# A change to a kernel

A Trainium2 kernel in raw Bass. Each change is traced through the code before it is run; then its result is given, and at the end why.

## The inputs

From the reference program:

~~~python
kernel_name = 'mk_gnn_ffn_d4_gnn_r32_202eb6'
~~~

The reference program's inputs, by name, type and shape:

~~~text
x: float32 [3125, 256]
src: int32 [50000]
dst: int32 [50000]
L0_gnn_W: float32 [256, 256]
L0_gnn_att_src: float32 [4, 64]
L0_gnn_att_dst: float32 [4, 64]
L0_gnn_bias: float32 [256]
L0_ffn_router_w: float32 [8, 256]
L0_ffn_w1: float32 [8, 256, 256]
L0_ffn_b1: float32 [8, 256]
L0_ffn_w2: float32 [8, 256, 256]
L0_ffn_b2: float32 [8, 256]
L1_gnn_W1: float32 [256, 256]
L1_gnn_a1_src: float32 [4, 64]
L1_gnn_a1_dst: float32 [4, 64]
L1_gnn_W2: float32 [256, 256]
L1_gnn_a2_src: float32 [1, 256]
L1_gnn_a2_dst: float32 [1, 256]
L1_ffn_U_i: float32 [256, 256]
L1_ffn_V_i: float32 [256, 256]
L1_ffn_b_i: float32 [256]
L1_ffn_U_f: float32 [256, 256]
L1_ffn_V_f: float32 [256, 256]
L1_ffn_b_f: float32 [256]
L1_ffn_U_c: float32 [256, 256]
L1_ffn_V_c: float32 [256, 256]
L1_ffn_b_c: float32 [256]
L1_ffn_U_o: float32 [256, 256]
L1_ffn_V_o: float32 [256, 256]
L1_ffn_b_o: float32 [256]
L2_gnn_W1: float32 [256, 256]
L2_gnn_b1: float32 [256]
L2_gnn_W2: float32 [256, 256]
L2_gnn_b2: float32 [256]
L2_gnn_W3: float32 [256, 256]
L2_gnn_b3: float32 [256]
L2_ffn_Wr: float32 [256, 8]
L2_ffn_br: float32 [8]
L2_ffn_ln_g: float32 [8, 256]
L2_ffn_ln_b: float32 [8, 256]
L2_ffn_W1: float32 [8, 256, 1024]
L2_ffn_b1: float32 [8, 1024]
L2_ffn_W2: float32 [8, 1024, 256]
L2_ffn_b2: float32 [8, 256]
L3_gnn_W: float32 [256, 256]
L3_ffn_Wg: float32 [256, 8]
L3_ffn_bg: float32 [8]
L3_ffn_W1: float32 [8, 256, 512]
L3_ffn_b1: float32 [8, 512]
L3_ffn_W2: float32 [8, 512, 256]
L3_ffn_b2: float32 [8, 256]
~~~

## The kernel

This version passes the check below. Parts that the changes do not touch are left out, as marked.

~~~python
import concourse.bass as bass
from concourse import mybir
from contextlib import ExitStack, contextmanager
N, E, D = 3125, 50000, 256
P, T = 125, 25
HUGE = 1.0e30
CAP = 3.0e38
TOL = 2.0 ** -18
EPS = 1e-5
W, FOLD, ROWE = 17, 782, 3070
SLOTS = 56
ROWS, LINE, LIST = 4 * W, 32 * 5, 96 * 5
# ... lines 13 to 18 left out
class Sig:
    def __init__(self, sem):
        self.sem, self.count, self.base = sem, 0, 0
    def by(self, k=1, times=1):
        self.count += k * times
        return self.sem, k
    def at(self, n):
        return self.sem, self.base + n
    def now(self):
        return self.sem, self.count
class Bodies:
    def __init__(self, block):
        self.block, self.given = block, set()
    def body(self, name, of, fn):
        self.given.add(name)
        return of(fn)
    def tensor(self, fn):
        return self.body("tensor", self.block.tensor, fn)
    def vector(self, fn):
        return self.body("vector", self.block.vector, fn)
    def scalar(self, fn):
        return self.body("scalar", self.block.scalar, fn)
    def gpsimd(self, fn):
        return self.body("gpsimd", self.block.gpsimd, fn)
    def sync(self, fn):
        return self.body("sync", self.block.sync, fn)
    def fill(self):
        for name, of in (("tensor", self.tensor), ("vector", self.vector), ("scalar", self.scalar),
                         ("gpsimd", self.gpsimd), ("sync", self.sync)):
            if name not in self.given:
                of(lambda e: e.nop())
class Core:
    def __init__(self, nc, a):
        self.nc, self.a = nc, a
        self.signals, self.spare, self.tensors, self.way = {}, {}, 0, "main"
    def sig(self, name, kind=""):
        key = self.way + kind, name
        if key not in self.signals:
            spare = self.spare.setdefault(self.way + kind, [])
            self.signals[key] = spare.pop() if spare else Sig(self.nc.alloc_semaphore(f"{self.way}{kind}_{name}"))
        s = self.signals[key]
        s.base = s.count
        return s
    def over(self):
        for kind in ("", "_soft", "_token"):
            for key in [x for x in self.signals if x[0] == self.way + kind]:
                self.spare.setdefault(self.way + kind, []).append(self.signals.pop(key))
    def token(self, name):
        return self.sig(name, "_token")
    def softs(self, name, n):
        return [self.sig(f"{name}{i}", "_soft") for i in range(n)]
    @contextmanager
    def block(self):
        with self.nc.Block() as block:
            bodies = Bodies(block)
            yield bodies
            bodies.fill()
    def sigs(self, name, n):
        return [self.sig(f"{name}{i}") for i in range(n)]
    def sb(self, ctx, shape, dt=f32):
        self.tensors += 1
        return ctx.enter_context(self.nc.sbuf_tensor(f"sb{self.tensors}", shape, dt))
    def bank(self, i, n=512, rows=128):
        return self.PS[0:rows, i, 0:n]
def broadcast_row(ap, parts):
    return ap.unsqueeze(0).broadcast_to([parts, ap.shape[0]])
def two_starts(e, out, src, sig):
    for lo, hi in ((0, 112), (112, P)):
        e.dma_start(out[lo:hi], src[lo:hi]).then_inc(*sig.by(16))
def indirect(ap):
    return bass.IndirectOffsetOnAxis(ap, 0)
def iota(e, out, pattern, base=0, up=0):
    return e.iota(out, pattern, base=base, channel_multiplier=up, allow_small_or_imprecise_dtypes=True)
class LayerNorm:
    def __init__(self, k, ctx, src, dst, tag="ln", loaded=None):
        self.loaded = loaded
        self.src, self.dst, self.k = src, dst, k
        self.st, self.mv, self.rs = k.sb(ctx, [P, T, 6]), k.sb(ctx, [P, T, 2]), k.sb(ctx, [P, T, 2])
        self.stats, self.root, self.normed = k.sig(tag + "_stats"), k.sig(tag + "_root"), k.sig(tag + "_normed")
    def vector(self, e):
        for t in range(T):
            if self.loaded is not None and t % 5 == 0:
# ... lines 101 to 113 left out
    def scalar(self, e):
        e.wait_ge(*self.stats.at(2))
        e.activation(self.rs[:, :, 0], self.mv[:, :, 1], ACT.Sqrt,
                     bias=self.k.epsc[0:P, :]).then_inc(*self.root.by())
# ... lines 118 to 126 left out
    def scalar_tile(self, e, t):
        e.wait_ge(*self.stats.at(3 * t + 2))
        e.activation(self.rs[:, t, 0:1], self.mv[:, t, 1:2], ACT.Sqrt,
                     bias=self.k.epsc[0:P, :]).then_inc(*self.root.by())
class Transposed:
# ... lines 132 to 135 left out
    def tensor(self, e):
        k = self.k
        for n in range(14):
            g, h = n // 2, n % 2
            if self.normed is not None:
# ... lines 141 to 189 left out
class SmallGemm:
# ... lines 191 to 193 left out
    def tensor(self, e):
        k, n = self.k, self.n
        self.turned.wait(e, 6)
        if self.free is not None:
# ... lines 198 to 215 left out
class EdgeTable:
    def __init__(self, k, c):
# ... lines 218 to 222 left out
        self.over = [k.sb(c, [P, 400]) for _ in range(3)]
# ... lines 224 to 294 left out
    def vector_first(self, e):
        vs, rec, sf, over = self.vs, self.rec, self.sf, self.over
# ... lines 297 to 317 left out
        for x in range(3):
            e.tensor_scalar(over[x][:, :], sf[:, :], float(FOLD * (x + 1)), None, ALU.is_ge).then_inc(*vs.by())
        for x in range(3):
            e.wait_ge(*vs.now())
            e.scalar_tensor_tensor(sf[:, :], over[x][:, :], -float(FOLD), sf[:, :], ALU.mult,
# ... lines 323 to 326 left out
        e.tensor_scalar(sf[:, :], over[0][:, :], 63.0, 1.0, ALU.mult, ALU.add).then_inc(*vs.by())
        e.wait_ge(*vs.now())
        e.scalar_tensor_tensor(sf[:, :], over[1][:, :], 4032.0, sf[:, :], ALU.mult, ALU.add).then_inc(*vs.by())
        e.wait_ge(*vs.now())
        e.scalar_tensor_tensor(rec[:, :, 2], over[2][:, :], 258048.0, sf[:, :], ALU.mult,
                               ALU.add).then_inc(*self.rec_set.by())
    def vector_second(self, e):
        vs, over = self.vs, self.over
# ... lines 335 to 345 left out
        e.tensor_tensor(over[0][:, :], self.next1[:, :], self.de[:, :], ALU.is_lt)
        e.tensor_tensor(over[1][:, :], self.next63[:, :], self.de[:, :], ALU.is_equal).then_inc(*vs.by())
        e.wait_ge(*vs.now())
        for x in range(2):
            e.tensor_reduce(self.bad[:, x:x + 1], over[x][:, :], AX.X, ALU.max).then_inc(*self.tallied.by())
# ... lines 351 to 381 left out
class Adjacency:
# ... lines 383 to 437 left out
    def scalar_fields(self, e, t):
# ... lines 439 to 451 left out
        e.activation(self.mask[:, :], self.A[:, 0:N], ACT.Relu, bias=self.huge[:, 0:1],
# ... lines 453 to 499 left out
def inverse_roots(k):
    nc = k.nc
    with ExitStack() as ctx:
        tmp = k.sb(ctx, [P, T, 3])
        vs, summed, rooted = k.sig("vstep"), k.sig("deg_ready"), k.sig("deg_rooted")
        with k.block() as block:
            @block.vector
            def _(e):
                e.tensor_scalar(tmp[:, :, 0], k.deg[:, :], 1.0, None, ALU.add)
                e.tensor_scalar(tmp[:, :, 1], k.deg[:, :], 1.0, None, ALU.max)
                e.tensor_scalar(tmp[:, :, 2], k.deg[:, :], 0.0, None, ALU.is_gt).then_inc(*summed.by())
                e.wait_ge(*rooted.at(1))
                e.reciprocal(k.dis0[:, :], tmp[:, :, 0])
                e.reciprocal(tmp[:, :, 1], tmp[:, :, 1]).then_inc(*vs.by())
                e.wait_ge(*vs.now())
                e.tensor_tensor(k.dis1[:, :], tmp[:, :, 1], tmp[:, :, 2], ALU.mult)
            @block.scalar
            def _(e):
                e.wait_ge(*summed.at(1))
                e.activation(tmp[:, :, 0:2], tmp[:, :, 0:2], ACT.Sqrt).then_inc(*rooted.by())
class Heads:
    def __init__(self, k, ctx, turned, WT, WN, AB, H, C, HA, SD):
        self.k, self.turned, self.H, self.C, self.HA, self.SD = k, turned, H, C, HA, SD
# ... lines 523 to 534 left out
    def ones(self):
        return self.HA[:, :, 0:self.terms].rearrange("p t (h c) -> p t h c", c=self.C + 1)
# ... lines 537 to 567 left out
    def scalar(self, e):
        k = self.k
        e.wait_ge(*self.ones_set.at(1))
        for i, ts in enumerate(PAIRS):
# ... lines 572 to 576 left out
            e.activation(self.HA[:, ts[0]:ts[0] + n, self.terms:self.terms + 2 * self.H],
                         k.PS[0:P, b:b + n, D:self.n], ACT.Copy).then_inc(*self.out.by())
    def vector(self, e):
        e.wait_ge(*self.out.at(13))
        e.tensor_copy(self.SD[:, :, :], self.HA[:, :, self.terms:self.terms + 2 * self.H]).then_inc(
            *self.terms_out.by())
class ToTable:
    def __init__(self, k, heads):
        self.k, self.heads, self.out = k, heads, k.sig("table_out")
    def sync(self, e):
        h = self.heads
        rows = self.k.HR.rearrange("(t p) c -> p t c", p=P)
        for i0, i1 in ((0, 4), (4, 7), (7, 10), (10, 12), (12, 13)):
            t0, t1 = 2 * i0, min(2 * i1, T)
            e.wait_ge(*h.out.at(i1))
            two_starts(e, rows[:, t0:t1, :], h.HA[:, t0:t1, 0:h.terms + h.H], self.out)
    def sync_end(self, e):
        e.wait_ge(*self.out.now())
def by_edges(k, HA, SD, loops, close, odd):
    nc = k.nc
    with ExitStack() as ctx:
# ... lines 598 to 633 left out
        close.signals(k)
        with k.block() as block:
# ... lines 636 to 693 left out
            def _(e):
# ... lines 695 to 703 left out
                def maxima(b):
                    ll, ds = k.PS[0:P, 4, 0:LIST].rearrange("p (e c) -> p e c", c=5), dms[b % 2]
                    d, s4 = SD[:, b, 4:8], SD[:, b, 0:4]
# ... lines 707 to 795 left out
                def sums(b):
                    s = k.PS[0:P, 6, 0:260].rearrange("p (h c) -> p h c", c=65)
                    e.wait_ge(*summed.at(b + 1))
                    if loops:
                        e.wait_ge(*self_exp.at(b + 1))
                        e.tensor_tensor(acc[:, :, :], HA[:, b, 0:260].rearrange("p (h c) -> p h c", c=65),
# ... lines 802 to 809 left out
                    close.vector_first(e, b, acc)
# ... lines 811 to 819 left out
                for i in range(T + 4):
# ... lines 821 to 830 left out
                    if 0 <= i - 3 < T:
                        close.vector_second(e, i - 3)
# ... lines 833 to 846 left out
            def _(e):
                for i in range(T + 4):
# ... lines 849 to 852 left out
                    if 0 <= i - 3 < T:
                        close.scalar(e, i - 3)
# ... lines 855 to 881 left out
            def _(e):
# ... lines 883 to 902 left out
                def turn(u, times, first=False):
                    e.wait_ge(dt_token.sem, 1).then_inc(dt_token.sem, -1)
                    for g in range(5):
                        if g >= 2 or (g == 0 and not first):
# ... lines 907 to 937 left out
                turn(0, 1, first=True)
# ... lines 939 to 960 left out
class CloseFirst:
    def __init__(self, k, ctx, bias):
        self.k, self.bias = k, bias
        self.rec, self.o, self.o2 = (k.sb(ctx, [P, 4, n]) for n in (1, 64, 64))
    def signals(self, k):
        self.vs, self.o_made, self.low_made, self.low_exp = (
            k.sig(s) for s in ("vstep", "o_made", "low_made", "low_exp"))
    def vector_first(self, e, b, acc):
# ... lines 969 to 976 left out
        e.tensor_tensor(o[:, :, :], o[:, :, :], self.bias[:, :].rearrange("p (h c) -> p h c", c=64),
# ... lines 978 to 983 left out
    def vector_second(self, e, b):
        x = self.k.X[:, b, :].rearrange("p (h c) -> p h c", c=64)
        e.wait_ge(*self.low_exp.at(b + 1))
        e.scalar_tensor_tensor(self.o[:, :, :], self.o[:, :, :], 0.0, self.o2[:, :, :], ALU.max,
                               ALU.add).then_inc(*self.vs.by())
        e.wait_ge(*self.vs.now())
        e.scalar_tensor_tensor(x, self.o[:, :, :], -1.0, x, ALU.add, ALU.add).then_inc(*self.vs.by())
class CloseSecond:
    def __init__(self, k, ctx, H1):
        self.H1, self.rec = H1, k.sb(ctx, [P, 4, 1])
    def signals(self, k):
        self.vs = k.sig("vstep")
    def vector_first(self, e, b, acc):
        vs, rec = self.vs, self.rec
        x = self.H1[:, b, :].rearrange("p (h c) -> p h c", c=64)
        e.tensor_scalar(rec[:, :, :], acc[:, :, 64:65], 1e-16, None, ALU.add).then_inc(*vs.by())
        e.wait_ge(*vs.now())
        e.reciprocal(rec[:, :, :], rec[:, :, :]).then_inc(*vs.by())
        e.wait_ge(*vs.now())
        e.tensor_tensor(x, acc[:, :, 0:64], rec[:, :, :].broadcast_to([P, 4, 64]), ALU.mult).then_inc(*vs.by())
        e.wait_ge(*vs.now())
        e.tensor_scalar(x, x, 0.0, None, ALU.max).then_inc(*vs.by())
    def scalar(self, e, b):
        pass
    def vector_second(self, e, b):
        pass
SETS = [range(0, 7), range(7, 13), range(13, 19), range(19, 25)]
class Counts:
    SLOTS = [0, 7, 0, 7]
# ... lines 1013 to 1019 stand in the diff
    def of(self, x, j):
        return self.ADS[:, self.SLOTS[x]:self.SLOTS[x] + len(SETS[x]), j * P:j * P + P]
    def sync(self, e):
        for x in range(2):
            self.load(e, x, self.early)
def dense_attention(k, counts, HA, SD, H1):
    nc = k.nc
    with ExitStack() as ctx:
        M, c1, c2, s2, s8, sc = (k.sb(ctx, [P, T]) for _ in range(6))
        s, d = SD[:, :, 0], SD[:, :, 1]
        flat = H1[:, :, :].rearrange("p t d -> p (t d)")
        SR, R1 = flat[:, 0:N], flat[:, N:2 * N]
        R2 = [k.sb(ctx, [P, 7 * P]) for _ in range(2)]
        negs = [k.sb(ctx, [P, N], bf16) for _ in range(3)]
        work = [k.sb(ctx, [P, 7 * P]) for _ in range(7)]
        rec = k.sb(ctx, [P, 7])
        units = [(x, j) for x in range(4) for j in range(T)]
        rows = [(v, g) for v in range(2) for g in GROUPS]
        halves = [(x, ts) for x in range(4) for ts in (SETS[x][0:4], SETS[x][4:])]
        ads_in, neg_in, neg_used = k.sigs("ads_in", 2), k.sigs("neg_in", 3), k.sig("neg_used")
        vs, terms_set, max_set = k.sig("vstep"), k.sig("terms_set"), k.sig("max_set")
        rows_full, rows_read, half_full, half_read = (
            k.sig(x) for x in ("rows_full", "rows_read", "half_full", "half_read"))
        relued, added, exped, masked = (k.sig(x) for x in ("relued", "added", "exped", "masked"))
        multiplied, sums_read = k.sig("multiplied"), k.sig("tiles_out")
        def span(x):
            return SETS[x][0] * P, len(SETS[x]) * P
        with k.block() as block:
            @block.sync
            def _(e):
# ... lines 1050 to 1056 left out
                counts.load(e, 2, ads_in[0])
                load_masks(range(16, 22))
                e.wait_ge(*masked.at(2 * T))
                counts.load(e, 3, ads_in[1])
                load_masks(range(22, T))
            @block.tensor
            def _(e):
# ... lines 1064 to 1076 left out
                for n, (v, ts) in enumerate(rows):
                    if n >= 8:
                        e.wait_ge(*rows_read.at(n - 7))
                    for x, t in enumerate(ts):
                        m = e.matmul(k.PS[0:P, n % 8, x * P:x * P + P], (sc, c1)[v][:, t:t + 1].broadcast_to([P, P]),
# ... lines 1082 to 1086 left out
                for u, (x, j) in enumerate(units):
# ... lines 1088 to 1092 left out
                    for n in range(len(SETS[x])):
                        if j == 0 and x > 0:
                            e.wait_ge(*sums_read.at(SETS[x - 1][0] + n + 1))
                        m = e.matmul(k.PS[0:P, n, 0:257], work[u % 7][:, n * P:n * P + P], HA[:, j, 0:257],
# ... lines 1097 to 1099 left out
            def _(e):
# ... lines 1101 to 1110 left out
                for u in range(len(units) + 3):
                    if u < len(units):
# ... lines 1113 to 1123 left out
                        e.activation(work[u % 7][:, 0:n], R1[:, lo:lo + n], ACT.Relu,
                                     bias=s8[:, j:j + 1]).then_inc(*relued.by())
                    if u >= 3:
# ... lines 1127 to 1130 left out
                        e.activation(w[:, 0:n], w[:, 0:n], ACT.Exp, bias=s2[:, j:j + 1]).then_inc(*exped.by())
            @block.vector
            def _(e):
# ... lines 1134 to 1138 left out
                def maxima_terms(x):
                    lo, hi = SETS[x][0], SETS[x][-1] + 1
                    m, c, dx = M[:, lo:hi], c2[:, lo:hi], SD[:, lo:hi, 1]
# ... lines 1142 to 1159 left out
                e.tensor_scalar(c1[:, :], d, 0.8, None, ALU.mult)
# ... lines 1161 to 1166 left out
                for u in range(len(units) + 3):
# ... lines 1168 to 1177 left out
                    if u >= 3:
# ... lines 1179 to 1182 left out
                        if u == 3:
                            e.wait_ge(*counts.early.now())
# ... lines 1185 to 1187 left out
                        e.scalar_tensor_tensor(v, v, CAP, counts.of(x, j), ALU.min, ALU.mult).then_inc(*masked.by())
# ... lines 1189 to 1195 left out
class AnyOrder:
    def __init__(self, k, ctx):
        self.k, nc = k, k.nc
        self.step, self.landed, self.slow = k.slow[0], k.slow[1 + k.unlisted % 3], k.slow
        k.unlisted += 1
# ... lines 1201 to 1279 left out
    def attention(self, ctx, H, C, HA, SD, loops, acc):
# ... lines 1281 to 1285 left out
        with k.block() as block:
            @block.vector
            def _(e):
                if loops:
                    e.tensor_copy(M[:, :, :], SD[:, :, 0:H])
# ... lines 1291 to 1324 left out
        d = SD[:, :, H:2 * H]
        with k.block() as block:
            @block.vector
            def _(e):
# ... lines 1329 to 1335 left out
                e.tensor_tensor(own[:, :, :], SD[:, :, 0:H], d, ALU.add).then_inc(step, 1)
# ... lines 1337 to 1352 left out
        with k.block() as block:
            @block.vector
            def _(e):
                for t in range(T):
                    out = acc[:, t, :].rearrange("p (h c) -> p h c", c=wide)
                    if loops:
                        e.tensor_tensor(out, HA[:, t, 0:H * wide].rearrange("p (h c) -> p h c", c=wide), own[:, t, :].unsqueeze(2).broadcast_to([P, H, wide]),
                                        ALU.mult)
                    else:
                        e.memset(out, 0.0)
        self.clear()
        with nc.Fori(0, 400) as i:
            self.chunk(i, True, True)
            with k.block() as block:
                @block.vector
                def _(e):
                    e.tensor_tensor(lg[:, :], self.hg[:, 260:260 + H], self.dm[:, 0:H], ALU.add).then_inc(step, 1)
                    e.wait_ge(step, 1)
                    e.scalar_tensor_tensor(lg[:, :], lg[:, :], 0.2, lg[:, :], ALU.mult, ALU.max).then_inc(step, 1)
                    e.wait_ge(step, 2)
                    e.tensor_tensor(lg[:, :], lg[:, :], self.dm[:, H:2 * H], ALU.subtract)
            with k.block() as block:
                @block.scalar
                def _(e):
                    e.activation(lg[:, :], lg[:, :], ACT.Exp)
            with k.block() as block:
                @block.vector
                def _(e):
                    v = self.hg[:, 0:H * wide].rearrange("p (h c) -> p h c", c=wide)
# ... lines 1382 to 1399 stand in the diff
        def any_order():
            with ExitStack() as c:
                acc = k.sb(c, [P, T, 260])
                slow = AnyOrder(k, c)
                slow.degrees(k.deg)
# ... lines 1405 to 1411 stand in the diff
        def _(e):
            for t in range(T):
                close.vector_first(e, t, acc[:, t, :].rearrange("p (h c) -> p h c", c=65))
                close.vector_second(e, t)
        @block.scalar
        def _(e):
            for t in range(T):
                close.scalar(e, t)
def attention_layer_two(k, SD, H1):
    with ExitStack() as ctx:
        close = CloseSecond(k, ctx, H1)
        def any_order():
            with ExitStack() as c:
                acc = k.sb(c, [P, T, 260])
                slow, none = AnyOrder(k, c), k.sb(c, [P, N], f16)
                slow.attention(c, 4, 64, None, SD, False, acc)
                with k.block() as block:
                    @block.gpsimd
                    def _(e):
                        e.memset(none[:, :], 0.0)
                with k.block() as block:
                    @block.sync
                    def _(e):
                        for x in range(2):
                            for t in SETS[x]:
                                e.dma_start(k.ADJ16[t], none[:, :]).then_inc(slow.landed, 16)
                        e.wait_ge(slow.landed, 16 * 13)
                slow.clear()
                close.signals(k)
                close_all(k, close, acc)
        either(k, lambda: by_edges(k, None, SD, False, close, 1), any_order)
def attention_layer_three(k, counts, HB, SD, H1):
    def any_order():
        with ExitStack() as c:
            flat = counts.flat[:, 0:2 * T * 257].bitcast(f32)
            acc = flat[:, 0:T * 257].rearrange("p (t c) -> p t c", c=257)
            rec, o = k.sb(c, [P, T, 1]), k.sb(c, [P, D])
            slow = AnyOrder(k, c)
            with k.block() as block:
                @block.sync
                def _(e):
                    e.wait_ge(*counts.early.now())
                    rows = k.HR.rearrange("(t p) c -> p t c", p=P)
                    e.dma_start(rows[:, :, 0:257], HB[:, :, 0:257]).then_inc(slow.landed, 16)
                    e.dma_start(rows[:, :, 260:261], SD[:, :, 0:1],
                                allow_slow_non_contiguous=True).then_inc(slow.landed, 16)
                    e.wait_ge(slow.landed, 32)
            slow.clear()
            slow.attention(c, 1, 256, HB, SD, False, acc)
            with k.block() as block:
                @block.vector
                def _(e):
                    e.tensor_scalar(rec[:, :, :], acc[:, :, 256:257], 1e-16, None, ALU.add).then_inc(slow.step, 1)
                    e.wait_ge(slow.step, 1)
                    e.reciprocal(rec[:, :, :], rec[:, :, :]).then_inc(slow.step, 1)
                    for t in range(T):
                        e.wait_ge(slow.step, 2 + 2 * t)
                        e.tensor_tensor(o[:, :], acc[:, t, 0:256], rec[:, t, :].broadcast_to([P, D]),
                                        ALU.mult).then_inc(slow.step, 1)
                        e.wait_ge(slow.step, 3 + 2 * t)
                        e.tensor_tensor(k.X[:, t, :], k.X[:, t, :], o[:, :], ALU.add).then_inc(slow.step, 1)
            slow.clear()
    either(k, lambda: dense_attention(k, counts, HB, SD, H1), any_order)
def gat_stage(k, bias, src, WT, WN, AB, H, C, HA, SD, counts=None):
    first = bias is not None
    nc, a = k.nc, k.a
    with ExitStack() as c:
        XT = k.sb(c, [128, 2, N])
        norm = None
        if src is None:
            XN = k.sb(c, [P, T, D])
            x_in, bias_in = k.sigs("x_in", 5), k.sig("bias_in")
            norm = LayerNorm(k, c, k.X, XN, loaded=x_in if first else None)
            src = XN
        turned = Transposed(k, src, XT, norm.normed if norm else None)
        heads = Heads(k, c, turned, a[WT], a[WN], a[AB], H, C, HA, SD)
        table = ToTable(k, heads) if H == 4 else None
        edges = EdgeTable(k, c) if first else None
        with k.block() as block:
            @block.sync
            def _(e):
                if first:
                    edges.sync(e)
                heads.sync(e)
                if counts:
                    counts.sync(e)
                if first:
# ... lines 1499 to 1502 left out
                    e.dma_start(bias[:, :], broadcast_row(a["L0_gnn_bias"], P)).then_inc(*bias_in.by(16))
                if first:
# ... lines 1505 to 1508 left out
                if first:
# ... lines 1510 to 1512 left out
            def _(e):
                heads.gpsimd(e)
                if first:
# ... lines 1516 to 1519 left out
            def _(e):
                if first:
# ... lines 1522 to 1529 left out
                if first:
# ... lines 1531 to 1542 left out
            def _(e):
                if first:
# ... lines 1545 to 1548 left out
                if first:
                    edges.vector_second(e)
                heads.vector(e)
                if first:
                    edges.vector_third(e)
    k.over()
L, NC = 25, 125
FREE = 9
def recurrence(k):
    nc = k.nc
    with ExitStack() as ctx:
        XG = k.sb(ctx, [128, L, 6, NC])
        HS = k.sb(ctx, [128, L, 2, NC])
        V = k.sb(ctx, [128, 2, 6, 128])
        gate_inputs(k, XG, V)
        k.over()
        state = Sweeps(k, ctx, XG, HS, V)
        state.run(FREE, False)
        more = nc.values_load(state.go_on[0:1, 0:1], min_val=0, max_val=1)
        nc.all_engine_barrier(sem_only=True)
        with nc.If(more == 1):
            with nc.Fori(0, 4):
                some = nc.values_load(state.go_on[0:1, 0:1], min_val=0, max_val=1)
                nc.all_engine_barrier(sem_only=True)
                with nc.If(some == 1):
                    with nc.Fori(0, (NC - FREE) // 4):
                        flag = nc.values_load(state.go_on[0:1, 0:1], min_val=0, max_val=1)
                        nc.all_engine_barrier(sem_only=True)
                        with nc.If(flag == 1):
                            state.run(1, True)
        recurrence_out(k, HS)
    k.over()
# ... lines 1581 to 1710 left out
def gate_inputs(k, XG, V):
    nc, a = k.nc, k.a
    with ExitStack() as c:
        XT = k.sb(c, [128, 2, N])
        U = k.sb(c, [128, 2, 6, 128])
        bg = k.sb(c, [128, 6])
        XN = k.sb(c, [P, T, D])
        norm = LayerNorm(k, c, k.X, XN)
        turned = Transposed(k, XN, XT, norm.normed)
# ... lines 1720 to 1727 left out
        with k.block() as block:
# ... lines 1729 to 1751 left out
            def _(e):
# ... lines 1753 to 1755 left out
                for n in range(0, len(items), 2):
                    out, src, bias = views(n)
                    e.wait_ge(*full.at(n + 1))
                    e.activation(out, src, ACT.Identity, bias=bias).then_inc(*biased[0].by())
            @block.vector
            def _(e):
# ... lines 1762 to 1764 left out
                for n in range(1, len(items), 2):
                    out, src, bias = views(n)
                    e.wait_ge(*full.at(n + 1))
                    e.tensor_scalar(out, src, bias, None, ALU.add).then_inc(*biased[1].by())
def recurrence_out(k, HS):
    nc = k.nc
    with ExitStack() as ctx:
# ... lines 1772 to 1801 left out
class Convolution:
    RING = 8
    def __init__(self, k, ctx, XN, weights, biases, dis, loops):
        self.k, self.weights, self.biases, self.dis, self.loops = k, weights, biases, dis, loops
        self.layers = n = len(weights)
        self.XN, self.HS, self.base = XN, k.sb(ctx, [P, T, D]), None
# ... lines 1808 to 1812 left out
        self.bias = [k.sb(ctx, [P, D]) for _ in biases]
# ... lines 1814 to 1818 left out
        self.norm = LayerNorm(k, ctx, k.X, self.XN)
        self.end = LayerNorm(k, ctx, k.X, self.XN, "end")
        self.ad_in = k.sigs("ad_in", self.RING)
        self.w_in, self.bias_in = k.sigs("w_in", n), k.sigs("bias_in", max(1, len(biases)))
        (self.turned, self.xt_out, self.multiplied, self.hs_out, self.topped, self.based, self.summed, self.finished,
         self.top_made, self.top_turned, self.top_spread, self.scale_made, self.halved, self.rest, self.vs) = (
# ... lines 1825 to 1827 left out
    def sync(self, e):
        for n, w in enumerate(self.weights):
            e.dma_start(self.w[n][:, :, :], w.rearrange("(k p) n -> p k n", p=128)).then_inc(*self.w_in[n].by(16))
        for n, b in enumerate(self.biases):
            e.dma_start(self.bias[n][:, :], broadcast_row(b, P)).then_inc(*self.bias_in[n].by(16))
# ... lines 1833 to 1836 left out
    def tensor_turn(self, e, u):
        k, t = self.k, u % T
        if u < T:
            e.wait_ge(*self.norm.normed.at(t + 1))
            src = self.XN[:, t, :]
# ... lines 1842 to 1866 left out
    def tensor_sums(self, e, v, js):
# ... lines 1868 to 1872 left out
        for j in js:
            if t == 0 and j % 5 == 0:
                e.wait_ge(*self.rest.at(5 * n + j // 5 + 1))
# ... lines 1876 to 1930 left out
    def vector_rows(self, e, u):
# ... lines 1932 to 1935 left out
        if self.loops:
# ... lines 1937 to 1940 left out
            b = e.scalar_tensor_tensor(self.base[:, t, :], self.HS[:, t, :], self.dis[:, t:t + 1], self.bias[n][:, :],
# ... lines 1942 to 1947 left out
    def vector_scale(self, e, n):
# ... lines 1949 to 1967 left out
        for x, t0 in enumerate(range(0, T, 5)):
            e.wait_ge(*self.halved.at(5 * n + x + 1))
            e.scalar_tensor_tensor(self.lo[:, t0:t0 + 5, :], self.HS[:, t0:t0 + 5, :], sc[:, 0:1],
                                   self.hi[:, t0:t0 + 5, :], ALU.mult, ALU.subtract).then_inc(*self.rest.by())
# ... lines 1972 to 2006 left out
class UnlistedConvolution:
# ... lines 2008 to 2010 left out
    def layer(self, W, dis, norm, bias, finish):
        k, HS = self.k, self.HS
        with ExitStack() as c:
# ... lines 2014 to 2017 left out
            with k.block() as block:
                @block.sync
                def _(e):
                    e.dma_start(w[:, :, :], W.rearrange("(k p) n -> p k n", p=128)).then_inc(*w_in.by(16))
                    if bias is not None:
                        e.dma_start(b[:, :], broadcast_row(bias, P)).then_inc(*bias_in.by(16))
# ... lines 2024 to 2044 left out
            k.over()
# ... lines 2046 to 2053 left out
            k.over()
def normalised(k, XN):
    with ExitStack() as c:
        norm = LayerNorm(k, c, k.X, XN)
# ... lines 2058 to 2060 left out
def convolutions(k, XN):
    nc, a = k.nc, k.a
    def listed():
        with ExitStack() as c:
            Convolution(k, c, XN, [a[f"L2_gnn_W{n}"] for n in (1, 2, 3)], [a[f"L2_gnn_b{n}"] for n in (1, 2, 3)], k.dis0,
                        True).run()
    def any_order():
        with ExitStack() as c:
            Y = k.sb(c, [P, T, D])
            conv = UnlistedConvolution(k, c, Y)
            for n in (1, 2, 3):
                def finish(e, ts, s, bias, vs):
                    t0, t1 = ts[0], ts[-1] + 1
                    y, hs = Y[:, t0:t1, :], conv.HS[:, t0:t1, :]
                    e.tensor_tensor(y, s, hs, ALU.add).then_inc(*vs.by())
                    e.wait_ge(*vs.now())
                    e.tensor_tensor(y, y, k.dis0[:, t0:t1].unsqueeze(2).broadcast_to([P, len(ts), D]),
                                    ALU.mult).then_inc(*vs.by())
                    e.wait_ge(*vs.now())
                    e.tensor_tensor(y, y, bias[:, :].unsqueeze(1).broadcast_to([P, len(ts), D]),
                                    ALU.add).then_inc(*vs.by())
                    e.wait_ge(*vs.now())
                    if n < 3:
                        e.tensor_scalar(y, y, 0.0, None, ALU.max).then_inc(*vs.by())
                    else:
                        e.tensor_tensor(k.X[:, t0:t1, :], k.X[:, t0:t1, :], y, ALU.add).then_inc(*vs.by())
                with ExitStack() as c1:
                    norm = LayerNorm(k, c1, k.X, Y) if n == 1 else None
                    conv.layer(a[f"L2_gnn_W{n}"], k.dis0, norm, a[f"L2_gnn_b{n}"], finish)
        normalised(k, XN)
    either(k, listed, any_order)
def last_convolution(k, XN):
    nc, a = k.nc, k.a
    def listed():
        with ExitStack() as c:
            Convolution(k, c, XN, [a["L3_gnn_W"]], [], k.dis1, False).run()
    def any_order():
        with ExitStack() as c:
            Y = k.sb(c, [P, T, D])
            conv, o = UnlistedConvolution(k, c, Y), k.sb(c, [P, 2, D])
            def finish(e, ts, s, bias, vs):
                t0, t1, y = ts[0], ts[-1] + 1, o[:, 0:len(ts), :]
                e.wait_ge(*vs.now())
                e.tensor_tensor(y, s, k.dis1[:, t0:t1].unsqueeze(2).broadcast_to([P, len(ts), D]),
                                ALU.mult).then_inc(*vs.by())
                e.wait_ge(*vs.now())
                e.tensor_tensor(k.X[:, t0:t1, :], k.X[:, t0:t1, :], y, ALU.add).then_inc(*vs.by())
            conv.layer(a["L3_gnn_W"], k.dis1, LayerNorm(k, c, k.X, Y), None, finish)
        normalised(k, XN)
    either(k, listed, any_order)
# ... lines 2111 to 2144 left out
class Routing:
    def __init__(self, k, ctx, turned, Wr, bias, norm, K):
        self.K = K
        self.k, self.Wr, self.bias, self.norm = k, Wr, bias, norm
# ... lines 2149 to 2155 left out
    def sync(self, e):
        e.dma_start(self.wr[:, :, :], self.Wr.rearrange("(k p) n -> p k n", p=128)).then_inc(*self.wr_in.by(16))
        if self.bias is not None:
            e.dma_start(self.br[:, :], broadcast_row(self.bias, P)).then_inc(*self.br_in.by(16))
# ... lines 2160 to 2163 left out
    def scalar(self, e):
        if self.norm is not None:
# ... lines 2166 to 2180 left out
    def vector(self, e):
# ... lines 2182 to 2186 left out
        if self.bias is not None:
# ... lines 2188 to 2192 left out
        if self.norm is not None:
# ... lines 2194 to 2209 left out
        if self.norm is not None:
# ... lines 2211 to 2215 left out
            if self.norm == "probs":
# ... lines 2217 to 2221 left out
class Placed:
    def __init__(self, k, ctx, keep, routing, XT):
# ... lines 2224 to 2231 left out
        self.number, self.spot, self.rest = k.sb(ctx, [P, 2 * T]), k.sb(ctx, [128, 128]), k.sb(ctx, [128, SLOTS])
        self.over, self.nt = k.sb(ctx, [128, 8, T]), k.sb(ctx, [128, 8])
# ... lines 2234 to 2242 left out
    def gpsimd(self, e):
# ... lines 2244 to 2251 left out
        iota(e, self.rest[:, :], [[128, SLOTS]], base=2 * N + P, up=1)
# ... lines 2253 to 2265 left out
    def vector(self, e):
# ... lines 2267 to 2281 left out
        e.tensor_tensor(self.over[:, :, :], run[:, T - 1, :].unsqueeze(2).broadcast_to([128, 8, T]),
# ... lines 2283 to 2285 left out
        e.tensor_reduce(self.bt[0][:, 1:9], self.over[:, :, :], AX.X, ALU.add)
# ... lines 2287 to 2343 left out
        e.tensor_tensor(none[:, :], none[:, :], self.rest[:, :], ALU.mult).then_inc(*vs.by())
# ... lines 2345 to 2349 left out
def experts(k, keep, room, hid, scale, out):
    nc = k.nc
    nh, nb, width = keep.nh, (hid + 511) // 512, keep.width
    with ExitStack() as ctx:
# ... lines 2354 to 2381 left out
        with k.block() as block:
            @block.sync
            def _(e):
# ... lines 2385 to 2390 left out
                if out is not None:
# ... lines 2392 to 2411 left out
            def _(e):
                keep.loaded(e)
                for i in range(SLOTS + 2):
# ... lines 2415 to 2434 left out
                    if 0 <= n < SLOTS:
                        if n == 0:
                            e.wait_ge(*keep.w2_in.at(128))
                        v = nc.values_load(
                            keep.expert[0:1, n:n + 1], engines=[mybir.EngineType.PE], min_val=0, max_val=7,
                            skip_runtime_bounds_check_because="a count of at most 7, by a minimum")
# ... lines 2441 to 2448 left out
            def _(e):
                keep.loaded(e)
                value = {}
                for i in range(SLOTS + 2):
                    n = i
                    if n < SLOTS:
                        value[n] = v = nc.values_load(
                            keep.expert[0:1, n:n + 1], engines=[mybir.EngineType.DVE], min_val=0, max_val=7,
                            skip_runtime_bounds_check_because="a count of at most 7, by a minimum")
# ... lines 2458 to 2477 left out
                    if 0 <= n < SLOTS:
                        v = value.pop(n)
# ... lines 2480 to 2493 left out
            def _(e):
                for n in range(SLOTS):
# ... lines 2496 to 2499 left out
                    for c in range(nh):
                        m = e.activation(hts[n % 2][:, c, :], hidden(n, c), ACT.Gelu, bias=cons[n % 4][:, c:c + 1])
                    m.then_inc(*h_out.by())
def mixture(k, XW, made, hid, W1, Wr, bias, norm, b2, CC, W2, residual, twice,
            out=None):
    nc, a = k.nc, k.a
    with ExitStack() as ctx:
        keep = Keep(k, ctx, hid, a[W1], a[W2], a[CC], twice)
        with ExitStack() as c:
            XN, XT = XW[0:P, :, :], keep.turned_rows(c)
            first = None if made else LayerNorm(k, c, k.X, XN)
            turned = Transposed(k, XN, XT, first.normed if first else None)
            second = LayerNorm(k, c, XN, XN, "ln2") if twice else None
            last = second if second else first
            routing = Routing(k, c, turned, a[Wr], a[bias] if bias else None, norm, keep.K)
            placed = Placed(k, c, keep, routing, XT)
            rows_out = k.sig("rows_out")
            with k.block() as block:
                @block.sync
                def _(e):
# ... lines 2520 to 2522 left out
                    for t0 in range(0, T, 5):
                        if last:
                            e.wait_ge(*last.normed.at(t0 + 5))
                        two_starts(e, rows[:, t0:t0 + 5, :], XN[:, t0:t0 + 5, :], rows_out)
                    e.wait_ge(*rows_out.now())
                @block.gpsimd
                def _(e):
                    routing.gpsimd(e)
                    placed.gpsimd(e)
                    if residual:
                        e.wait_ge(*first.normed.at(T))
                        e.tensor_tensor(k.X[:, :, :], k.X[:, :, :], XN[:, :, :], ALU.add)
# ... lines 2535 to 2540 left out
                def _(e):
                    if first:
                        first.scalar(e)
                    turned.scalar(e)
                    if second:
                        second.scalar(e)
                    routing.scalar(e)
                @block.vector
                def _(e):
                    if first:
                        first.vector(e)
                    turned.vector(e)
                    if second:
                        second.vector(e)
                    routing.vector(e)
                    e.wait_ge(*routing.vs.now())
                    placed.vector(e)
        k.over()
        experts(k, keep, XW, hid, twice, out)
        k.over()
def program(nc, a):
    k = Core(nc, a)
    with ExitStack() as top:
        k.ADJ16 = nc.dram_tensor("adj16", (T, P, N), f16).ap()
        k.NEG = nc.dram_tensor("neg", (T, P, N), bf16).ap()
        k.HR = nc.dram_tensor("features", (N, 264), f32).ap()
        k.DM = nc.dram_tensor("maxima", (N, 8), f32).ap()
        k.LIN = [nc.dram_tensor(f"edge_terms{i}", (ROWS * LINE + LIST - LINE,), f32).ap() for i in range(2)]
        k.PICK = nc.dram_tensor("row_picks", (ROWS, N), f32).ap()
        k.XR = nc.dram_tensor("rows_x", (N, D), f32).ap()
        k.YT = nc.dram_tensor("rows_y", (2 * N + P + SLOTS * 128, D), f32).ap()
# ... lines 2572 to 2577 stand in the diff
        k.ident, k.ones, k.epsc = k.sb(top, [128, 128]), k.sb(top, [128, 128]), k.sb(top, [128, 1])
        k.deg, k.dis0, k.dis1 = (k.sb(top, [P, T]) for _ in range(3))
        k.redo = k.sb(top, [1, 1], i32)
        k.at = k.sb(top, [128, T], i32)
# ... lines 2582 to 2620 stand in the diff
    out = {k: x[k] for k in (
        "x", "src", "dst", "L0_gnn_W", "L0_gnn_bias", "L0_ffn_w1", "L0_ffn_w2", "L0_ffn_b2",
        "L1_gnn_W1", "L1_gnn_W2", "L2_gnn_W1", "L2_gnn_b1", "L2_gnn_W2", "L2_gnn_b2", "L2_gnn_W3",
        "L2_gnn_b3", "L2_ffn_Wr", "L2_ffn_br", "L2_ffn_W1", "L2_ffn_W2", "L2_ffn_b2", "L3_gnn_W",
        "L3_ffn_Wg", "L3_ffn_bg", "L3_ffn_W1", "L3_ffn_W2", "L3_ffn_b2")}
    for k in ("i", "o", "c"):
        out[f"L1_ffn_U_{k}"] = x[f"L1_ffn_U_{k}"]
        out[f"L1_ffn_V_{k}"] = x[f"L1_ffn_V_{k}"]
        out[f"L1_ffn_b_{k}"] = np.ascontiguousarray(x[f"L1_ffn_b_{k}"].reshape(2, 128).T)
    for name, key in (("L0_gnn_WT", "L0_gnn_W"), ("L1_gnn_W1T", "L1_gnn_W1"), ("L1_gnn_W2T", "L1_gnn_W2"),
                      ("L0_ffn_router_wT", "L0_ffn_router_w")):
        out[name] = np.ascontiguousarray(x[key].T)
    for name, s, d in (("L0_gnn_AB", "L0_gnn_att_src", "L0_gnn_att_dst"),
                       ("L1_gnn_AB1", "L1_gnn_a1_src", "L1_gnn_a1_dst"),
                       ("L1_gnn_AB2", "L1_gnn_a2_src", "L1_gnn_a2_dst")):
        h, c = x[s].shape
        block = np.zeros((256, 2 * h), x[s].dtype)
        for i in range(h):
            block[i * c:(i + 1) * c, i] = x[s][i]
            block[i * c:(i + 1) * c, h + i] = x[d][i]
        out[name] = block
    for name, keys in (("L0_ffn_C", ("L0_ffn_b1",)), ("L2_ffn_C", ("L2_ffn_b1", "L2_ffn_ln_g", "L2_ffn_ln_b")),
                       ("L3_ffn_C", ("L3_ffn_b1",))):
        parts = [x[k].reshape(8, -1, 128).transpose(0, 2, 1) for k in keys]
        both = np.concatenate(parts, axis=2)
        out[name] = np.ascontiguousarray(both.reshape(8 * 128, both.shape[2]))
    return out
def kernel(**inputs):
    import concourse.bacc as _bacc
# ... lines 2650 to 2653 left out
    for name, v in laid_out(inputs).items():
        arrays[f"in_{name}"] = v
        args[name] = nc.dram_tensor(f"in_{name}", v.shape, _mybir.dt.from_np(v.dtype), kind="ExternalInput").ap()
    args["out"] = nc.dram_tensor("out_0", (3125, 256), _mybir.dt.float32, kind="ExternalOutput").ap()
# ... lines 2658 to 2660 left out
~~~

## The check

Each version is built for the chip and then run in the instruction-level simulator with its race detector on. The run must end, and the outputs must be finite and agree with the reference within bounds. A version can fail by a data race, a semaphore race, a deadlock, NaN or inf, wrong values, a read of memory that it has not written, or a refusal by the build. The simulator fills memory that was never written with NaN and refuses most reads of bytes that still belong to an earlier tile.

## Change 1, to the kernel above

~~~diff
--- before.py
+++ after.py
@@ -1013,7 +1013,7 @@
     def __init__(self, k, ctx):
         self.k, self.flat = k, k.sb(ctx, [P, 13 * N + 1], f16)
         self.ADS = self.flat[:, 0:13 * N].rearrange("p (n c) -> p n c", c=N)
-        self.early = Sig(k.nc.alloc_semaphore("counts_early"))
+        self.early, k.early.count = k.early, 0
     def load(self, e, x, sig):
         for n, t in enumerate(SETS[x]):
             two_starts(e, self.ADS[:, self.SLOTS[x] + n, :], self.k.ADJ16[t], sig)
@@ -1382,18 +1382,22 @@
                     e.tensor_tensor(v, v, lg[:, :].unsqueeze(2).broadcast_to([P, H, wide]), ALU.mult)
             self.add_chunk(acc, self.hg[:, 0:H * wide], H * wide)
             self.clear()
-def either(k, listed, any_order):
+def ways(k):
     nc = k.nc
-    for value, fn in ((0, listed), (1, any_order)):
-        if fn is None:
-            continue
+    for value, way in ((0, "listed"), (1, "unlisted")):
         flag = nc.values_load(k.redo[0:1, 0:1], min_val=0, max_val=1)
         nc.all_engine_barrier(sem_only=True)
         with nc.If(flag == value):
-            k.way = ("listed", "unlisted")[value]
-            fn()
-            k.over()
-            k.way = "main"
+            yield way
+def both_ways(k, rest):
+    counts = {s: s.count for spare in k.spare.values() for s in spare}
+    for k.listed in (way == "listed" for way in ways(k)):
+        for s in (s for spare in k.spare.values() for s in spare):
+            s.count = counts.get(s, 0)
+        rest()
+def either(k, listed, any_order):
+    (listed if k.listed else any_order)()
+    k.over()
 def attention_layer_one(k, HA, SD, bias):
     with ExitStack() as ctx:
         close = CloseFirst(k, ctx, bias)
@@ -1405,7 +1409,13 @@
                 slow.attention(c, 4, 64, HA, SD, True, acc)
                 close.signals(k)
                 close_all(k, close, acc)
-        either(k, lambda: by_edges(k, HA, SD, True, close, 0), any_order)
+        for k.way in ways(k):
+            if k.way == "listed":
+                by_edges(k, HA, SD, True, close, 0)
+            else:
+                any_order()
+            k.over()
+        k.way = "main"
 def close_all(k, close, acc):
     with k.block() as block:
         @block.vector
@@ -2572,6 +2582,7 @@
         k.EP = nc.dram_tensor("table", (ROWE, W * 4), f32).ap()
         k.loop = [nc.alloc_semaphore(s) for s in ("gated", "acted", "stepped")]
         k.slow = [nc.alloc_semaphore(s) for s in ("slow_step", "slow_landed0", "slow_landed1", "slow_landed2")]
+        k.early = Sig(nc.alloc_semaphore("counts_early"))
         k.unlisted = 0
         k.PS = top.enter_context(nc.psum_tensor("ps", [128, 8, 512], f32))
         k.X = k.sb(top, [P, T, D])
@@ -2582,39 +2593,41 @@
         k.lists = k.sb(top, [P, T])
         constants(k)
         k.over()
+        def rest():
+            inverse_roots(k)
+            k.over()
+            with ExitStack() as c:
+                mixture(k, k.sb(c, [128, T, D]), False, 256, "L0_ffn_w1", "L0_ffn_router_wT", None, "probs",
+                        "L0_ffn_b2", "L0_ffn_C", "L0_ffn_w2", True, False)
+            with ExitStack() as c0:
+                H1 = k.sb(c0, [P, T, D])
+                with ExitStack() as c:
+                    SD = k.sb(c, [P, T, 8])
+                    with ExitStack() as c1:
+                        HA = k.sb(c1, [P, T, 268])
+                        gat_stage(k, None, None, "L1_gnn_W1T", "L1_gnn_W1", "L1_gnn_AB1", 4, 64, HA, SD)
+                    attention_layer_two(k, SD, H1)
+                with ExitStack() as c:
+                    HB, SD = k.sb(c, [P, T, 259]), k.sb(c, [P, T, 2])
+                    counts = Counts(k, c)
+                    gat_stage(k, None, H1, "L1_gnn_W2T", "L1_gnn_W2", "L1_gnn_AB2", 1, 256, HB, SD, counts)
+                    attention_layer_three(k, counts, HB, SD, H1)
+            recurrence(k)
+            with ExitStack() as c:
+                XN = k.sb(c, [128, T, D])
+                convolutions(k, XN[0:P, :, :])
+                mixture(k, XN, True, 1024, "L2_ffn_W1", "L2_ffn_Wr", "L2_ffn_br", "plain", "L2_ffn_b2", "L2_ffn_C",
+                        "L2_ffn_W2", False, True)
+            with ExitStack() as c:
+                XN = k.sb(c, [128, T, D])
+                last_convolution(k, XN[0:P, :, :])
+                mixture(k, XN, True, 512, "L3_ffn_W1", "L3_ffn_Wg", "L3_ffn_bg", None, "L3_ffn_b2", "L3_ffn_C",
+                        "L3_ffn_W2", False, False, a["out"])
         with ExitStack() as c:
             HA, SD, bias = k.sb(c, [P, T, 268]), k.sb(c, [P, T, 8]), k.sb(c, [P, D])
             gat_stage(k, bias, None, "L0_gnn_WT", "L0_gnn_W", "L0_gnn_AB", 4, 64, HA, SD)
             attention_layer_one(k, HA, SD, bias)
-        inverse_roots(k)
-        k.over()
-        with ExitStack() as c:
-            mixture(k, k.sb(c, [128, T, D]), False, 256, "L0_ffn_w1", "L0_ffn_router_wT", None, "probs", "L0_ffn_b2",
-                    "L0_ffn_C", "L0_ffn_w2", True, False)
-        with ExitStack() as c0:
-            H1 = k.sb(c0, [P, T, D])
-            with ExitStack() as c:
-                SD = k.sb(c, [P, T, 8])
-                with ExitStack() as c1:
-                    HA = k.sb(c1, [P, T, 268])
-                    gat_stage(k, None, None, "L1_gnn_W1T", "L1_gnn_W1", "L1_gnn_AB1", 4, 64, HA, SD)
-                attention_layer_two(k, SD, H1)
-            with ExitStack() as c:
-                HB, SD = k.sb(c, [P, T, 259]), k.sb(c, [P, T, 2])
-                counts = Counts(k, c)
-                gat_stage(k, None, H1, "L1_gnn_W2T", "L1_gnn_W2", "L1_gnn_AB2", 1, 256, HB, SD, counts)
-                attention_layer_three(k, counts, HB, SD, H1)
-        recurrence(k)
-        with ExitStack() as c:
-            XN = k.sb(c, [128, T, D])
-            convolutions(k, XN[0:P, :, :])
-            mixture(k, XN, True, 1024, "L2_ffn_W1", "L2_ffn_Wr", "L2_ffn_br", "plain", "L2_ffn_b2", "L2_ffn_C",
-                    "L2_ffn_W2", False, True)
-        with ExitStack() as c:
-            XN = k.sb(c, [128, T, D])
-            last_convolution(k, XN[0:P, :, :])
-            mixture(k, XN, True, 512, "L3_ffn_W1", "L3_ffn_Wg", "L3_ffn_bg", None, "L3_ffn_b2", "L3_ffn_C",
-                    "L3_ffn_W2", False, False, a["out"])
+        both_ways(k, rest)
 def laid_out(inputs):
     import numpy as np
     x = {k: np.ascontiguousarray(v) for k, v in inputs.items()}
~~~

### Trace

1. The hunks, in order.
- `Counts.__init__`: `early` is no longer allocated here. It takes the shared `k.early` and sets the Python `count` to 0.
- `either` is split into `ways` (a generator yielding inside `nc.If(flag == value)`), `both_ways` (records the spare signals' counts, restores them before each `rest()`), and a new `either` that chooses in Python by `k.listed` and leaves `k.way` alone.
- `attention_layer_one`: loops `for k.way in ways(k)`, with `k.over()` in each branch, then `k.way = "main"`.
- `program`: allocates `counts_early` once.
- `program`: everything from `inverse_roots` to the last `mixture` becomes `rest()`, traced twice by `both_ways`. No shape, bank or index changes. The semaphore bookkeeping changes: `Sig.count`, `Sig.base`, the spare pools.

2. Does the generator keep the traced code inside the `If`? `yield way` stands inside `with nc.If(flag == value):`, and the context is left only when the loop asks for the next item. In `attention_layer_one` the first trip traces `by_edges` and `k.over()` under value 0, and the second traces `any_order` under value 1. The third request closes the second `If`. `for k.way in ...` assigns the attribute on each trip, so the pools are "listed" and "unlisted" as in the old `either`, and `k.way = "main"` follows. The emitted sequence for layer one is unchanged. In `both_ways` the inner generator expression drives `ways(k)` the same way, so each `rest()` lies inside its own `If`.

3. Which branch runs? `k.redo` is 0 or 1 and its writer is in lines left out. Each `ways` trip loads it again with `nc.values_load(k.redo...)`. If it stays constant, exactly one copy of `rest()` executes. Before the change every `either` read the same flag, so one way per stage was chosen by the same value. No printed line inside `rest()` writes `k.redo`.

4. Are all live signals in the snapshot? `counts` is built from `k.spare` only. `gat_stage` ends with `k.over()` in way "main", which returns kinds "", "_soft" and "_token". Each branch of layer one ends with `k.over()` in its own way. `CloseFirst.__init__` allocates tensors only, and `close.signals(k)` runs inside the branches. So `k.signals` is empty at `both_ways`, and every `Sig` is in a spare list with its count recorded.

5. First copy (listed, value 0). The restore loop writes back the same counts. All of `rest()` runs with `k.way == "main"`, so `k.sig` pops from "main", "main_soft" and "main_token". Take a main signal with count c after layer zero's `gat_stage`. The main code executed unconditionally, so the hardware value is also c, and `s.base = s.count` gives c. `at(1)` then waits for c+1, which is the first increment of the new use. The "listed" and "unlisted" pools, whose counts may disagree with the hardware because one branch was skipped, are never popped again, since the keys are `self.way + kind`.

6. Second copy (unlisted, value 1). Is the state after the first copy complete? The last call, `mixture`, ends with `experts(...)` then `k.over()`, so all signals are back in spare. Old signals are restored to c. Signals allocated during the first copy are not in `counts` and get `counts.get(s, 0)` = 0. If this copy executes, the first did not, so those semaphores were never incremented and the Python count of 0 agrees with an untouched semaphore. `base` is refreshed on each `sig()` call. The pop order differs between copies, but every `Sig` carries its own semaphore and count, so the pairing holds.

7. Does sharing the "main" pool between stage code and branch code collide on a name? In `attention_layer_two`, `gat_stage` has called `k.over()` just before, and `CloseSecond.__init__` takes no signal. `by_edges` then calls `close.signals(k)`, giving "vstep" in "main", and `either` ends with `k.over()`. `attention_layer_three` likewise follows a `gat_stage`. `convolutions` follows `recurrence`, which ends in `k.over()`, and `last_convolution` follows `mixture`. Does the new `k.over()` in "main" release a signal still needed later? The one signal that crosses from `gat_stage` into `dense_attention` is `counts.early`, which is not in `k.signals`. The signals of `Keep` are taken inside `mixture`, which contains no `either`.

8. Reuse of a semaphore across stages. A signal released by `gat_stage` can now be popped by `by_edges` or `dense_attention` with base at the full count. This is sound if all earlier increments are known to have landed before the new waits are evaluated. A DMA signal whose last increments were never waited on could let a later `wait_ge` for less than the full total be met by a mix of increments. `ToTable.sync_end` waits `self.out.now()`, and `mixture` waits `rows_out.now()`. The load signals of `Heads`, and the end of `by_edges` and `dense_attention`, are in lines left out, so this cannot be followed further. The kinds "_soft" and "_token" keep separate pools. A token is consumed with `then_inc(dt_token.sem, -1)`, and its balance at the end of the block is in lines left out.

9. `counts.early`. `Counts.sync` loads sets 0 and 1: 7 + 6 = 13 tiles, two starts each, 16 each, so 13 × 32 = 416. Each copy builds one `Counts`, setting the count to 0, then counts up to 416. The listed reader has `e.wait_ge(*counts.early.now())` at `u == 3`, which is 416, traced after `gat_stage`. The unlisted reader waits for the same 416 on the sync queue. Only one copy executes and nothing else increments the semaphore, so it runs from 0 to 416 and the wait names the full total. The Trainium skill, "DMA: Bandwidth & Descriptors", warns that partial counts on a shared DMA semaphore can be filled by later transfers; a wait for the full 416 avoids that.

10. The removed barriers. Each old `either` issued two `nc.all_engine_barrier(sem_only=True)` with flag loads, and these go for four stages. Is data now unordered, for example `HA` written in `gat_stage` and gathered from `k.HR` in `by_edges`? Each stage is its own `nc.Block()`, and printed code depends on block ends for engine ordering, as in `inverse_roots` and the three consecutive blocks on `lg`. The table's DMA is closed by `sync_end`, whose call site is left out. The removed barriers never waited for DMA completion semaphores, so their removal drops no landing wait. The early loads into `ADS` stay in flight across blocks and are closed by step 9's wait.

11. Other state traced twice. `k.unlisted` only rotates `k.slow[1 + k.unlisted % 3]` and advances only in `AnyOrder`, with `slow.clear()` after use. SBUF names stay unique through `self.tensors += 1`, and allocations unwind through `ExitStack`, so the peak does not grow. Semaphore names are `f"{self.way}{kind}_{name}"`; one name could be allocated twice only when the pool is empty, and the merged pool holds more spares than before. `recurrence` and `AnyOrder` now nest `Fori`, `If` and `values_load` one level deeper and the program roughly doubles. The Trainium skill gives no figure for what limits that.

12. Weighing. No printed line gives a certain fault. The counts agree with the hardware in either copy through the snapshot and restore in `both_ways`. The riskiest new access is the read of `counts.of(x, j)` under the shared semaphore, closed by `k.early.count = 0` together with `wait_ge(*counts.early.now())` at 416. The remaining risks, a reused signal with increments outstanding (step 8) and a build limit on nesting, registers or names (step 11), rest on unseen lines. The forecast is a pass.

Verdict before the run: it passes the check (chance of passing: 62 in 100).

### Result

The version passed the check. It also gave the right result on a Trainium2 chip.

## Why change 1 passed

A near version read memory that it had not written, or went out of bounds:

~~~text
RuntimeError: Attempt to read data for sbuf tensor sb75 (id: 80) accessed memory that's potentially conflicting with
  - sb12 (line 80, 
~~~

From that version to this one (the hunks that bear on the fault; 4 others are left out):

~~~diff
--- before.py
+++ after.py
@@ -2586,10 +2594,5 @@
         constants(k)
         k.over()
-        def first(c):
-            return k.sb(c, [P, T, 268]), k.sb(c, [P, T, 8]), k.sb(c, [P, D])
         def rest():
-            with ExitStack() as c:
-                HA, SD, bias = first(c)
-                attention_layer_one(k, HA, SD, bias)
             inverse_roots(k)
             k.over()
@@ -2622,6 +2625,7 @@
                         "L3_ffn_W2", False, False, a["out"])
         with ExitStack() as c:
-            HA, SD, bias = first(c)
+            HA, SD, bias = k.sb(c, [P, T, 268]), k.sb(c, [P, T, 8]), k.sb(c, [P, D])
             gat_stage(k, bias, None, "L0_gnn_WT", "L0_gnn_W", "L0_gnn_AB", 4, 64, HA, SD)
+            attention_layer_one(k, HA, SD, bias)
         both_ways(k, rest)
 def laid_out(inputs):
~~~

The weakest place is where `rest()` begins. `gat_stage` writes `HA`, `SD` and `bias` for layer zero, and `attention_layer_one` reads them. This version allocates all three once and calls `attention_layer_one(k, HA, SD, bias)` inside the same `with ExitStack() as c:` as `gat_stage`, so the reader uses the tensors that were written. `rest()` starts afterwards, at `inverse_roots(k)`.

The near version closed that block after `gat_stage`, then called `first(c)` again inside `rest()`. `Core.sb` numbers every allocation anew, so layer one read fresh tensors lying over the bytes of freed ones. The rule comes from the message: a read under the name sb75 of bytes that belong to sb12 is refused. The printed allocations before `constants(k)` number 10, so sb12 is likely the first `SD`, or the first `HA` if `constants` allocates one tensor; sb75 is likely one of the second set. What a chip does with the near version: not run.

The other risk is Python counts traced twice. `s.count = counts.get(s, 0)` and `k.early.count = 0` restart each copy from the values the semaphores hold when that copy executes, and `wait_ge(*counts.early.now())` names the full 13 × 32 = 416. One value of `k.redo` executes one copy; the other copy is not shown run.

The trace in hindsight. Steps 5, 6 and 9 decided it; 416 and the four stages recount correctly. No step checked the lifetime of `HA`, `SD` and `bias`, where the near version broke.

False:
- Step 4, "every `Sig` is in a spare list": `k.early` is in none.
- Step 11, `AnyOrder` "one level deeper": it stays under one `nc.If`, since the new `either` opens none; `recurrence` does go deeper.
- Step 11, "the merged pool holds more spares": "listed" and "unlisted" spares stay apart from "main".
- Step 11, "the program roughly doubles": overstated. Only the stages of `rest()` outside `either` are emitted twice; each branch of `either` is emitted once, as before, and so are layer zero's `gat_stage` and `attention_layer_one`.

Steps 3, 8 and 10 rested on left-out lines; step 10's "never waited" was a guess. The build settles step 11's limits; the run settles step 8 for the executed copy only.

To carry over. When stages are moved into a function traced once per branch, check that every SBUF tensor read inside is the same allocation that its writer used and is still open, not a second allocation of the same shape. Check also that each Python semaphore count is reset to the value the semaphore holds when that branch executes.
